# A change to a kernel

A Trainium2 kernel in raw Bass. Each change is traced through the code before it is run; then its result is given, and at the end why.

## The inputs

From the reference program:

~~~python
kernel_name = 'mk_macaron_d1_jaxref_r4_38c966'
~~~

The reference program's inputs, by name, type and shape:

~~~text
L0_attn_x: float32 [4, 512, 512]
L0_attn_w_in: float32 [2560, 512]
L0_attn_w_out: float32 [512, 512]
L0_ffn_switch_w: float32 [8, 262144]
L0_ffn_switch_b: float32 [8]
L0_ffn_w1: float32 [8, 32, 32]
L0_ffn_b1: float32 [8, 32]
L0_ffn_w2: float32 [8, 32, 32]
L0_ffn_b2: float32 [8, 32]
L0_ffn_w3: float32 [512, 512]
L0_ffn_b3: float32 [512]
~~~

## The kernel

This version passes the check below. Parts that the changes do not touch are left out, as marked.

~~~python
from contextlib import ExitStack
import concourse.bass as bass
from concourse import mybir
P = 128
ALU = mybir.AluOpType
ACT = mybir.ActivationFunctionType
AX = mybir.AxisListType
F32 = mybir.dt.float32
F32R = mybir.dt.float32r
BF16 = mybir.dt.bfloat16
B, S, D = 4, 512, 512
NT = S // P
KC = D // P
E, TOPK = 8, 2
HD = 32
HPC = P // HD
CHUNK = 64
ROLES = 5
GUARD = 1e-6
LN_EPS = 1e-5
RMS_EPS = 1.1920928955078125e-07
A_MIN, A_MAX = 0.6, 0.9995
TAKEN = -3e38
FB = HD + 1
RT = 2
RC = HD // RT
PAIR = 2
HALF = PAIR * HD
JOB_Q, JOB_A, JOB_V, JOB_K, JOB_G = range(ROLES)
IN_JOBS = ROLES * KC
H_JOBS = TOPK * KC
class Steps:
    def __init__(self, eng, sem):
        self.eng, self.sem, self.base, self.n = eng, sem, 0, 0
    def mark(self, ins):
        self.n += 1
        ins.then_inc(self.sem, 1)
        return self.base + self.n
    def wait(self, value):
        self.eng.wait_ge(self.sem, value)
    def do(self, ins):
        self.wait(self.mark(ins))
def macaron_kernel(nc, x, w_in, w_out, switch_w, switch_b, w1, b1, w2, b2, w3, b3, out):
    x2_dram = nc.dram_tensor("x2_dram", (B, S, D), F32).ap()
    with ExitStack() as ctx:
        def sb(name, shape, dt=F32, into=ctx):
            return into.enter_context(nc.sbuf_tensor(name, shape, dt))
        def sem(name):
            return ctx.enter_context(nc.semaphore(name))
# ... lines 50 to 157 left out
        def weights(of):
            return dict(sel=of[0:2], w1_hi=of[2], w1_lo=of[3], w2_hi=of[4], w2_lo=of[5])
# ... lines 160 to 167 left out
        def is_late(f):
            return isinstance(f, int) and f >= B
        def ffn_set(f):
            return (late1 if f % 2 else late0) if is_late(f) else ffn0
        def ffn_input(f):
            if isinstance(f, int) and f > B:
                return ((xa1, s_xa1, 16), (x1p, s_xa2, 16), (xa, s_xa, 16 * (B + 1)))[f - B - 1]
            if isinstance(f, int) and f == 0:
                return xa, s_x0, NT - 1
            return xa, s_xa, 16 * f
        def hid_set(f, c):
            return hid1 if is_late(f) and c % 2 else hid0
        banks = [ctx.enter_context(nc.psum_tensor(f"bank{i}", [P, 512], F32)) for i in range(8)]
# ... lines 181 to 187 left out
        SW_PARTS = [1, 1, 4, 4]
# ... lines 189 to 228 left out
        s_t2h = sem("s_t2h")
        s_t2a = sem("s_t2a")
        s_t2v = sem("s_t2v")
# ... lines 232 to 247 left out
        FIRST = ["O0", "O1", "O2", "O3", "W0", "W1", "W2", "W3"]
        ROW = ["A0", "A1", "O0", "O1", "O2", "O3", "A2", "W0", "W1", "W2", "W3", "A3"]
        row_base = len(FIRST)
        last_base = row_base + (B - 1) * len(ROW)
        late_base = last_base + NT
        def bank_of(job, name=None):
            return {"A2": t_bank[0], "last A2": t_bank[0], "last A3": t_bank[1]}.get(name, o_bank[job % 2])
        def job_first(name):
            return FIRST.index(name)
        def job_row(b, name):
            return b * len(ROW) + (row_base + ROW.index(name))
        def job_last(name):
            return last_base + int(name[1])
        def b2_of(f):
            if isinstance(f, int):
                return b2_col[:, f % B:f % B + 1]
            return b2_row[:]
        def job_ffn(f, name):
            if is_late(f):
                return job_late(f, name)
            return job_first(name) if isinstance(f, int) and f == 0 else job_row(f - 1, name)
        def job_late(f, name):
            n, r = int(name[1]), f - B
            if name[0] == "O":
                return late_base + (n if r == 0 else KC + 8 * (r - 1) + 2 * n + 1)
            return late_base + KC + (8 * r + 2 * n if r < B - 1 else 8 * (B - 1) + n)
        EVENTS = [(0, t, 0, B) for t in range(NT)]
        EVENTS += [(1, 0, 0, B - 1), (1, 1, 0, B - 1), (1, 0, B - 1, B), (1, 1, B - 1, B),
                   (1, 2, 0, B - 1), (1, 2, B - 1, B), (1, 3, 0, B - 1), (1, 3, B - 1, B)]
        def event(phase, t, whole):
            return 1 + max(n for n, (p, u, lo, hi) in enumerate(EVENTS) if (p, u) == (phase, t)
                           and (whole or lo == 0))
        def mm3(pe, res, a_hi, a_lo, b_hi, b_lo, start, stop):
            pe.matmul(res, a_hi, b_hi, start=start, stop=False)
            pe.matmul(res, a_hi, b_lo, start=False, stop=False)
            return pe.matmul(res, a_lo, b_hi, start=False, stop=stop)
# ... lines 284 to 286 left out
            def row_of(src, f):
                return src[f].rearrange("(t p) d -> p t d", p=P)
            def chunk_load(src, t, rows):
                dst = xa if t % 2 == 0 else x1p
                sp.dma_start(dst[:, 0:rows], src[0:rows, t * P:(t + 1) * P, :].rearrange("b p d -> p b d")
                             ).then_inc(s_xr[t % 2], 16)
            def first_load(t):
                sp.dma_start(first_chunk[t][:], x[:, t * P:(t + 1) * P, :].rearrange("b p d -> p b d")
                             ).then_inc(s_xc[t], 16)
            def weight_load(t):
                n = E * D // SW_PARTS[t]
                src = switch_w[:, t].rearrange("p d e c -> p (d e c)")
                dst = route_w[:, t].rearrange("p d e c -> p (d e c)")
                for i in range(SW_PARTS[t]):
                    sp.dma_start(dst[:, i * n:(i + 1) * n], src[:, i * n:(i + 1) * n]).then_inc(s_sw[t][i], 16)
# ... lines 302 to 319 left out
            def store_x2(b, t, src, job):
                sp.wait_ge(s_obf, job + 1)
                sp.dma_start(x2_dram[b, t * P:(t + 1) * P, :], src[:, t, :]).then_inc(s_x2, 16)
# ... lines 323 to 357 left out
        def _(pe):
            def route(phase):
                if phase == 1:
                    pe.wait_ge(s_obf, last_base + 1)
                for t in range(NT):
                    if phase == 0 and t == NT - 1:
                        for c in range(KC):
                            t1(0, c, None, False)
                    pe.wait_ge(s_rn, event(phase, t, True))
                    xn = xnw if t % 2 == 0 else xnr
                    for d in range(D // HD):
                        if d % (D // HD // SW_PARTS[t]) == 0:
                            pe.wait_ge(s_sw[t][d // (D // HD // SW_PARTS[t])], 16 * (phase + 1))
                        for j in range(RT):
                            tile = slice(j * B * RC, (j + 1) * B * RC)
                            mm = pe.matmul(o_bank[0][tile, 0:E * RC], xn[:, d * P:(d + 1) * P][:, tile],
                                           route_w[:, t, d, :, j * RC:(j + 1) * RC],
                                           start=(t == 0 and d == 0), stop=(t == NT - 1 and d == D // HD - 1))
                    mm.then_inc(s_rm, 1)
            def logits(phase):
                if phase == 1:
                    pe.wait_ge(s_obf, last_base + 2)
                pe.wait_ge(s_mix, phase + 1)
                pe.matmul(o_bank[1][:, 0:B * E], ones[:], lmix[:].rearrange("p b e -> p (b e)"),
                          start=True, stop=True).then_inc(s_lg, 1)
            def t1(f, c, after_row, after_ffn):
                if c == 0:
                    pe.wait_ge(s_xn, NT * (f + 1))
                if c >= 2:
                    pe.wait_ge(s_xtl, KC * f + c - 1)
                elif after_row is not None:
                    pe.wait_ge(s_mse if c == 0 else s_qn, KC * (after_row + 1))
                elif after_ffn:
                    pe.wait_ge(s_xtl, KC * f - 1 + c)
                for t in range(NT):
                    src = x1[:, t, c * P:(c + 1) * P] if isinstance(f, int) and f == 0 else (
                        xnw[:, t * D + c * P:t * D + (c + 1) * P])
                    tp = pe.transpose(t_bank[c % 2][:, t * P:(t + 1) * P], src, ident[:])
                tp.then_inc(s_t1, 1)
            def hidden(f, c, after_row, after_ffn):
                use = ffn_set(f)
                if c == 0:
                    pe.wait_ge(s_sel[0], f + 1)
                pe.wait_ge(s_t1e, KC * f + c + 1)
                pe.wait_ge(s_xtl, KC * f + c + 1)
                for k in range(PAIR):
                    j = PAIR * c + k
                    if j >= 4:
                        pe.wait_ge(s_gelu, H_JOBS * f + j - 3)
                    elif after_row is not None:
                        pe.wait_ge(s_ina, IN_JOBS * after_row + 17 + j)
                    elif after_ffn:
                        pe.wait_ge(s_gelu, H_JOBS * f - 3 + j)
                half = [slice(k * HALF, (k + 1) * HALF) for k in range(PAIR)]
                dst = [in_bank[(PAIR * c + k) % 4][:] for k in range(PAIR)]
                for k in range(PAIR):
                    pe.matmul(dst[k], use["w1_hi"][half[k], :], use["xt_hi"][half[k], c, :], start=True, stop=False)
                for k in range(PAIR):
                    pe.matmul(dst[k], use["w1_lo"][half[k], :], use["xt_hi"][half[k], c, :], start=False, stop=False)
                for k in range(PAIR):
                    pe.matmul(dst[k], use["w1_hi"][half[k], :], use["xt_lo"][half[k], c, :], start=False,
                              stop=True).then_inc(s_h, 1)
            def bank_free(job):
                pe.wait_ge(s_obf, job - 1)
            def experts_out(f, c, job, bank, first=False):
# ... lines 423 to 433 left out
                    mm = mm3(pe, bank[:], use["w2_hi"][:].rearrange("p j c -> p (j c)")[:, out_cols],
                             use["w2_lo"][:].rearrange("p j c -> p (j c)")[:, out_cols], hi[:, k, :],
                             lo[:, k, :], False, k == PAIR - 1)
                mm.then_inc(s_ob, 1)
            def project(t, bank, a_hi, a_lo, w_hi, w_lo, chunks=range(KC), chunk_wait=lambda k: None):
                tok = slice(t * P, (t + 1) * P)
                for k in chunks:
                    chunk_wait(k)
                    mm = mm3(pe, bank[:], a_hi[:, k, tok], a_lo[:, k, tok], w_hi[:, k, :], w_lo[:, k, :],
                             k == 0, k == KC - 1)
                if chunks[-1] == KC - 1:
                    mm.then_inc(s_ob, 1)
            def w3_tile(f, t, job, bank):
                use = ffn_set(f)
                def z_ready(k):
                    if t == 0:
                        pe.wait_ge(s_obf, job_ffn(f, f"O{k}") + 1)
                bank_free(job)
                project(t, bank, use["z_hi"], use["z_lo"], w3_hi, w3_lo, chunk_wait=z_ready)
            def out_tile(b, t, bank, chunks=range(KC)):
                if t == 0:
                    pe.wait_ge(s_yh, KC * b + chunks[-1] + 1)
                    pe.wait_ge(s_yl, KC * b + chunks[-1] + 1)
                project(t, bank, y_hi, y_lo, wo_hi, wo_lo, chunks)
            def t2(b, t):
                if t == 0:
                    pe.wait_ge(s_gelu, H_JOBS * (b + 1))
                pe.wait_ge(s_xn1, NT * b + t + 1)
                for c in range(KC):
                    tp = pe.transpose(in_bank[t][:, c * P:(c + 1) * P],
                                      xnw[:, t * D + c * P:t * D + (c + 1) * P], ident[:])
                tp.then_inc(s_t2, 1)
            def q_sums(b, c):
                pe.wait_ge(s_sq, KC * b + c + 1)
                if c >= 1:
                    pe.wait_ge(s_mse, KC * b + c)
                for t in range(NT):
                    mm = pe.matmul(t_bank[0][:, t * HPC:(t + 1) * HPC], q_sq[:, t * P:(t + 1) * P],
                                   head_of[:], start=True, stop=True)
                mm.then_inc(s_ms, 1)
            def q_scales(b, c):
                pe.wait_ge(s_rsw, KC * b + c + 1)
                if c >= 1:
                    pe.wait_ge(s_qn, KC * b + c)
                for t in range(NT):
                    mm = pe.transpose(t_bank[1][:, t * P:(t + 1) * P],
                                      rs_wide[:, t].rearrange("p j c -> p (j c)"), ident[:])
                mm.then_inc(s_rst, 1)
            def in_part(b, first):
                for c in range(KC):
                    if first:
                        pe.wait_ge(s_whi, c + 1)
                        pe.wait_ge(s_wlo, (1, 2, 4, 3)[c])
                    for r in range(ROLES):
                        j = ROLES * c + r
                        bank = in_bank[j % 4]
                        if j >= 4:
                            pe.wait_ge(s_ina, IN_JOBS * b + j - 3)
                        if j == 0:
                            pe.wait_ge(s_t2h, NT * (b + 1))
                            for k in range(KC):
                                pe.matmul(bank[:], win_hi[:, c, r, k, :], xh[:, k, :], start=(k == 0), stop=False)
                            pe.wait_ge(s_t2v, NT * (b + 1))
                            for k in range(KC):
                                pe.matmul(bank[:], win_hi[:, c, r, k, :], xl[:, k, :], start=False, stop=False)
                            pe.wait_ge(s_t2a, NT * (b + 1))
                        else:
                            for k in range(KC):
                                pe.matmul(bank[:], win_hi[:, c, r, k, :], xh[:, k, :], start=(k == 0), stop=False)
                                pe.matmul(bank[:], win_hi[:, c, r, k, :], xl[:, k, :], start=False, stop=False)
                                if k == 1 and r == JOB_A:
                                    q_sums(b, c)
                                if k == 1 and r == JOB_K:
                                    q_scales(b, c)
                        for k in range(KC):
                            mm = pe.matmul(bank[:], win_lo[:, c, r, k, :], xbf[:, k, :], start=False,
                                           stop=(k == KC - 1))
                        mm.then_inc(s_in, 1)
            def row_end(b):
                f = b + 1
                def do(name, chunks=range(KC)):
                    job, n = job_row(b, name), int(name[1])
                    bank = bank_of(row_base + ROW.index(name), name)
                    if name[0] == "O":
                        experts_out(f, n, job, bank)
                    elif name[0] == "W":
                        w3_tile(f, n, job, bank)
                    else:
                        if chunks[0] == 0 and bank in o_bank:
                            bank_free(job)
                        if isinstance(b, int) and b == 0 and name == "A0":
                            pe.wait_ge(s_woh, 1)
                            pe.wait_ge(s_wol, 1)
                        out_tile(b, n, bank, chunks)
                for c in range(KC):
                    t1(f, c, b, False)
                    if c < 2:
                        do(f"A{c}", range(KC - 1))
                hidden(f, 0, b, False)
                hidden(f, 1, b, False)
                for name in ("A0", "A1"):
                    do(name, range(KC - 1, KC))
                do("O0")
                hidden(f, 2, b, False)
                do("O1")
                hidden(f, 3, b, False)
                do("O2")
                do("A2", range(2))
                do("O3")
                do("A2", range(2, KC))
                for t in range(NT - 1):
                    do(f"W{t}")
                t2(f, 0)
                do("W3")
                t2(f, 1)
                do("A3", range(2))
                t2(f, 2)
                do("A3", range(2, KC))
                t2(f, 3)
            pe.wait_ge(s_pc, 1)
            route(0)
            logits(0)
            hidden(0, 0, None, False)
            hidden(0, 1, None, False)
            for c in range(KC):
                job = job_first(f"O{c}")
                experts_out(0, c, job, bank_of(job), c < 2)
                if c < 2:
                    hidden(0, c + 2, None, False)
            pe.wait_ge(s_w3h, 1)
            pe.wait_ge(s_w3l, 1)
            for t in range(NT):
                if t == 3:
                    t2(0, 0)
                job = job_first(f"W{t}")
                w3_tile(0, t, job, bank_of(job))
            for t in range(1, NT):
                t2(0, t)
            in_part(0, True)
            row_end(0)
            with pe.Fori(1, B - 1) as b:
                in_part(b, False)
                row_end(b)
            in_part(B - 1, False)
            for chunks in (range(KC - 1), range(KC - 1, KC)):
                for t in range(NT):
                    if chunks[0] == 0:
                        if t < 2:
                            bank_free(job_last(f"A{t}"))
                        else:
                            pe.wait_ge(s_mse if t == 2 else s_qn, KC * B)
                    out_tile(B - 1, t, bank_of(job_last(f"A{t}"), f"last A{t}"), chunks)
            route(1)
            pe.wait_ge(s_obf, late_base)
            for c in range(KC):
                t1(B, c, B - 1, False)
                if c == 1:
                    logits(1)
            hidden(B, 0, B - 1, False)
            hidden(B, 1, B - 1, False)
            for f in range(B, 2 * B):
                for c in range(KC):
                    if f > B:
                        job = job_late(f - 1, f"W{c}")
                        w3_tile(f - 1, c, job, bank_of(job))
                    job = job_late(f, f"O{c}")
                    experts_out(f, c, job, bank_of(job))
                    if c < 2:
                        hidden(f, c + 2, B - 1, f > B)
                    if f + 1 < 2 * B:
                        if c in (1, 2):
                            t1(f + 1, 2 * c - 2, None, True)
                            t1(f + 1, 2 * c - 1, None, True)
                        if c == 3:
                            hidden(f + 1, 0, None, True)
                            hidden(f + 1, 1, None, True)
            for t in range(NT):
                job = job_late(2 * B - 1, f"W{t}")
                w3_tile(2 * B - 1, t, job, bank_of(job))
        @block.scalar
        def _(act):
            def table_loads():
                for n, w in enumerate((w1, w2)):
                    act.dma_start(tab[n][:, 0:HD, :], w.partition_broadcast(HPC)).then_inc(s_small, 16)
                act.dma_start(tab[1][:, HD, :], b1.partition_broadcast(HPC)).then_inc(s_small, 16)
                act.dma_start(b2_tab[:], b2.partition_broadcast(HPC)).then_inc(s_small, 16)
                act.dma_start(b3_half[:], b3.partition_broadcast(P)).then_inc(s_small, 16)
                act.dma_start(sw_bias[:], switch_b.partition_broadcast(P)).then_inc(s_small, 16)
            def load_table(func):
                act.activation(table_out[:], two[:], func)
            def route_exp(phase):
                act.wait_ge(s_sh, phase + 1)
                act.activation(probs[:], lg[:], ACT.Exp).then_inc(s_exp, 1)
            def t1_out(f, c):
                use = ffn_set(f)
                act.wait_ge(s_t1, KC * f + c + 1)
                act.activation(use["xt_hi"][:, c, :], t_bank[c % 2][:], ACT.Copy).then_inc(s_t1e, 1)
            def gelu(f, c):
                if c == 0:
                    act.wait_ge(s_sel[1], f + 1)
                for k in range(TOPK):
                    act.wait_ge(s_h, H_JOBS * f + TOPK * c + k + 1)
                    if is_late(f) or not (isinstance(f, int) and f == 0 and c == 0):
                        bufs = 2 if is_late(f) else 1
                        act.wait_ge(s_hl, H_JOBS * f + TOPK * (c - bufs) + k + 1)
                    act.activation(hid_set(f, c)[0][:, k, :], in_bank[(TOPK * c + k) % 4][:], ACT.Gelu,
                                   bias=ffn_set(f)["sel"][1][:, HD:FB]).then_inc(s_gelu, 1)
            def hidden_hi(f, c, read_job):
                src, hi, _ = hid_set(f, c)
                if read_job is not None:
                    act.wait_ge(s_ob, read_job + 1)
                for k in range(TOPK):
                    act.wait_ge(s_gelu, H_JOBS * f + TOPK * c + k + 1)
                    act.activation(hi[:, k, :], src[:, k, :], ACT.Copy).then_inc(s_hh, 1)
            def z_out(f, c, job):
                act.wait_ge(s_ob, job_ffn(f, f"O{c}") + 1)
                use = ffn_set(f)
                act.activation(use["z_hi"][:, c, :], bank_of(job)[:], ACT.Identity,
                               bias=b2_of(f)).then_inc(s_zh, 1)
            def ffn(f, job, begun):
                t1_out(f, 0)
                t1_out(f, 1)
                begun()
                gelu(f, 0)
                t1_out(f, 2)
                gelu(f, 1)
                t1_out(f, 3)
                for c in range(KC):
                    z_out(f, c, job(f"O{c}"))
                    if c < 2:
                        gelu(f, c + 2)
            def t2_out(b):
                for t in range(NT):
                    act.wait_ge(s_t2, NT * b + t + 1)
                    src = in_bank[t][:].rearrange("p (c s) -> p c s", c=KC)
                    cols = slice(t * P, (t + 1) * P)
                    act.activation(xh[:, :, cols], src, ACT.Copy).then_inc(s_t2h, 1)
                    act.activation(xbf[:, :, cols], src, ACT.Copy).then_inc(s_t2a, 1)
            def y_out(b, c):
                act.wait_ge(s_y, KC * b + c + 1)
                act.activation(y_hi[:, c, :], yt[:], ACT.Copy).then_inc(s_yh, 1)
            def group(b, c):
                def bank(r):
                    act.wait_ge(s_in, IN_JOBS * b + ROLES * c + r + 1)
                    return in_bank[(ROLES * c + r) % 4][:]
                src = bank(JOB_Q)
                if c >= 1:
                    act.wait_ge(s_ms, KC * b + c)
                act.activation(q_sq[:], src, ACT.Square).then_inc(s_sq, 1)
                if c >= 1:
                    act.wait_ge(s_qm, KC * b + c)
                act.activation(qt[:], src, ACT.Copy).then_inc(s_ina, 1)
                act.wait_ge(s_ms, KC * b + c + 1)
                if c >= 1:
                    act.wait_ge(s_rs, KC * b + c)
                act.activation(ms[:], t_bank[0][:, 0:NT * HPC], ACT.Identity, scale=1.0 / HD,
                               bias=rms_eps[:]).then_inc(s_mse, 1)
                src = bank(JOB_A)
                act.activation(decay[:], src, ACT.Sigmoid, bias=two[:]).then_inc(s_ina, 1)
                src = bank(JOB_V)
                if c >= 1:
                    act.wait_ge(s_y, KC * b + c)
                    y_out(b, c - 1)
                act.activation(vt[:], src, ACT.Copy).then_inc(s_ina, 1)
                src = bank(JOB_K)
                act.activation(kt[:], src, ACT.Tanh).then_inc(s_ina, 1)
                src = bank(JOB_G)
                act.activation(gt[:], src, ACT.Sigmoid).then_inc(s_ina, 1)
            def attention(b):
                for c in range(KC):
                    group(b, c)
            def row_ffn(b):
                def begun():
                    y_out(b, KC - 1)
                    load_table(ACT.Gelu)
                ffn(b + 1, lambda name: row_base + ROW.index(name), begun)
                t2_out(b + 1)
                load_table(ACT.Sigmoid)
            def split_in(g):
                act.wait_ge(s_raw[2 + g], 16)
                act.activation(win_hi[:, g].rearrange("p r k n -> p (r k n)"), raw[:, (g + 2) % 3, :],
                               ACT.Copy).then_inc(s_whi, 1)
            def first_ffn():
                for c in range(KC):
                    t1_out(0, c)
                act.wait_ge(s_raw[0], 16)
                act.activation(w3_hi[:], w3_raw[:], ACT.Copy, scale=0.5).then_inc(s_w3h, 1)
                route_exp(0)
                gelu(0, 0)
                gelu(0, 1)
                split_in(0)
                for c in range(KC):
                    z_out(0, c, job_first(f"O{c}"))
                    if c < 2:
                        gelu(0, c + 2)
            table_loads()
            for t in range(1, NT):
                act.wait_ge(s_xc[t], 16)
                if t == 1:
                    act.wait_ge(s_rn, event(0, 0, True))
                act.activation(xa[:, t, :], first_chunk[t][:, 0, :], ACT.Copy).then_inc(s_x0, 1)
            act.wait_ge(s_small, 16 * 6)
            act.activation(b3_half[:], b3_half[:], ACT.Copy, scale=0.5).then_inc(s_b3, 1)
            act.wait_ge(s_pc, 1)
            first_ffn()
            for g in range(1, KC):
                split_in(g)
            t2_out(0)
            load_table(ACT.Sigmoid)
            act.wait_ge(s_raw[1], 16)
            act.activation(wo_hi[:], wo_raw[:], ACT.Copy).then_inc(s_woh, 1)
            act.wait_ge(s_wlo, 3)
            attention(0)
            row_ffn(0)
            with act.Fori(1, B - 1) as b:
                attention(b)
                row_ffn(b)
            attention(B - 1)
            y_out(B - 1, KC - 1)
            for c in range(KC):
                t1_out(B, c)
            route_exp(1)
            for c in range(2):
                gelu(B, c)
                hidden_hi(B, c, None)
            for f in range(B, 2 * B):
                for c in range(KC):
                    z_out(f, c, job_late(f, f"O{c}"))
                    if f + 1 < 2 * B:
                        if c in (1, 2):
                            t1_out(f + 1, 2 * c - 2)
                            t1_out(f + 1, 2 * c - 1)
                        if c == 3:
                            for n in range(2):
# ... lines 768 to 800 left out
            def route_rstd(n):
                _, t, lo, hi = EVENTS[n]
                pool.wait_ge(s_rv, n + 1)
                pool.tensor_tensor(rstd[:, lo:hi, t], mv[:, lo:hi, t, 1], neg_half[:, 0:hi - lo],
                                   ALU.pow).then_inc(s_rp, 1)
            def residual_bias(f, t):
                ap = ffn_input(f)[0][:, t, :]
                pool.wait_ge(s_xn, NT * f + t + 1)
                pool.tensor_tensor(ap, ap, b3_half[:], ALU.add).then_inc(s_xb, 1)
            def ln_rstd(b):
                for t in range(NT):
                    pool.wait_ge(s_v1, NT * b + t + 1)
                    pool.tensor_tensor(rstd1[:, t:t + 1], mv1[:, t, 1:2], neg_half[:, 0:1],
                                       ALU.pow).then_inc(s_p1, 1)
            def group(b, c):
                pool.wait_ge(s_mse, KC * b + c + 1)
                if c >= 1:
                    pool.wait_ge(s_rsw, KC * b + c)
                pool.tensor_tensor(rs[:], ms[:], neg_half[:], ALU.pow).then_inc(s_rs, 1)
                pool.wait_ge(s_rs, KC * b + c + 1)
                if c >= 1:
                    pool.wait_ge(s_rst, KC * b + c)
                pool.tensor_tensor(rs_wide[:].rearrange("p t j c -> p (t j) c"),
                                   rs[:].unsqueeze(2).to_broadcast([P, NT * HPC, HD]),
                                   ones[:, 0:1].unsqueeze(2).to_broadcast([P, NT * HPC, HD]),
                                   ALU.mult).then_inc(s_rsw, 1)
# ... lines 827 to 859 left out
        def _(ve):
            own = Steps(ve, s_ve)
            def route_event(n):
# ... lines 863 to 870 left out
                def src(b):
                    return x1[:, t, :] if lo > 0 else slot[:, b, :]
# ... lines 873 to 877 left out
                own.wait(m)
                ve.tensor_scalar(mv[:, lo:hi, t, 1], mv[:, lo:hi, t, 1], LN_EPS, None, ALU.add).then_inc(s_rv, 1)
                ve.wait_ge(s_rp, n + 1)
                if phase == 0:
# ... lines 882 to 891 left out
                def over_e(ap):
                    return ap.unsqueeze(2).to_broadcast([P, B, E])
# ... lines 894 to 919 left out
            def by_half(phase):
                own.do(ve.tensor_copy(pick_p[0:HALF], pick[0:HALF, :, 0, :]))
                own.do(ve.tensor_copy(pick_p[HALF:P], pick[HALF:P, :, 1, :]))
            def gate(phase):
                ve.wait_ge(s_exp, phase + 1)
                own.do(ve.tensor_reduce(red[:], probs[:], AX.X, ALU.add))
                own.do(ve.reciprocal(red[:], red[:]))
                own.do(ve.tensor_tensor(probs[:], probs[:], red[:].unsqueeze(2).to_broadcast([P, B, E]), ALU.mult))
                m = own.mark(ve.tensor_tensor(pick_g[:], pick_p[:], probs[:], ALU.mult))
                n = own.mark(ve.tensor_tensor(eq[:], pick[:, :, 0, :], pick[:, :, 1, :], ALU.add))
                own.wait(m)
                m = own.mark(ve.tensor_reduce(gate_p[:], pick_g[:], AX.X, ALU.add))
                own.wait(n)
                own.do(ve.tensor_tensor(eq[:], eq[:], probs[:], ALU.mult))
                own.do(ve.tensor_tensor(eq[:], eq[:], b2_tab[:].unsqueeze(1).to_broadcast([P, B, E]), ALU.mult))
                own.do(ve.tensor_reduce(b2_col[:], eq[:], AX.X, ALU.add))
                own.wait(m)
            def select(row, f, n):
                use = ffn_set(f)
                w_diag = use["w_diag"]
                if n == 0:
                    prod, out = use["prod"][:, :, 0:HD, :], use["sel"][0]
                    for k in range(TOPK):
                        m = own.mark(ve.tensor_tensor(
                            prod[:, k], tab[0][:, 0:HD, :],
                            pick[:, bass.ds(row, 1), k, :].to_broadcast([P, HD, E]), ALU.mult))
                    own.wait(m)
                    for k in range(TOPK):
                        m = own.mark(ve.tensor_reduce(out[:, k, :], prod[:, k], AX.X, ALU.add))
                    own.wait(m)
                    for k in range(TOPK):
                        m = own.mark(ve.tensor_tensor(
                            w_diag[:, k], out[:, k, :].unsqueeze(1).to_broadcast([P, PAIR, HD]),
                            pair_of[:].unsqueeze(2).to_broadcast([P, PAIR, HD]), ALU.mult))
                    own.wait(m)
                    full = w_diag[:].rearrange("p k j c -> p (k j c)")
                    hi, lo = use["w1_hi"][:], use["w1_lo"][:]
                else:
                    prod, out = use["prod"][:, 0], use["sel"][1]
                    own.do(ve.tensor_tensor(prod, tab[1][:], pick_p[:, bass.ds(row, 1), :].to_broadcast([P, FB, E]),
                                            ALU.mult))
                    own.do(ve.tensor_reduce(out[:], prod, AX.X, ALU.add))
                    own.do(ve.scalar_tensor_tensor(
                        out=w_diag[:, 0], in0=out[:, 0:HD].unsqueeze(1).to_broadcast([P, PAIR, HD]),
                        scalar=gate_p[:, bass.ds(row, 1)], in1=pair_of[:].unsqueeze(2).to_broadcast([P, PAIR, HD]),
                        op0=ALU.mult, op1=ALU.mult))
                    if is_late(f):
                        ve.wait_ge(s_pad, 2)
                    full = w_diag[:, 0].rearrange("p j c -> p (j c)")
                    hi, lo = use["w2_hi"][:, 1, :], use["w2_lo"][:, 1, :]
                    if not isinstance(f, int):
                        own.mark(ve.tensor_copy(b2_row[:], b2_col[:, bass.ds(row, 1)]))
                own.do(ve.tensor_copy(hi, full))
                ve.tensor_tensor(lo, full, hi, ALU.subtract).then_inc(s_sel[n], 1)
                ve.wait_ge(s_sel[n], f + 1)
            def normalise(f, row):
                src, *loaded = ffn_input(f)
                ve.wait_ge(*loaded)
                for t in range(NT):
                    ve.tensor_scalar(xnw[:, t * D:(t + 1) * D], src[:, t, :], mv[:, bass.ds(row, 1), t, 0],
                                     rstd[:, bass.ds(row, 1), t], ALU.subtract, ALU.mult).then_inc(s_xn, 1)
            def split_hidden(f, c, read_job):
                src, hi, lo = hid_set(f, c)
                for k in range(TOPK):
                    ve.wait_ge(s_gelu, H_JOBS * f + TOPK * c + k + 1)
                    if k == 0 and read_job is not None:
                        ve.wait_ge(s_ob, read_job + 1)
                    own.do(ve.tensor_copy(hi[:, k, :], src[:, k, :]))
                    ve.tensor_tensor(lo[:, k, :], src[:, k, :], hi[:, k, :], ALU.subtract).then_inc(s_hl, 1)
            def hidden_lo(f, c):
                src, hi, lo = hid_set(f, c)
                for k in range(TOPK):
                    ve.wait_ge(s_hh, H_JOBS * (f - B) + TOPK * c + k + 1)
                    ve.tensor_tensor(lo[:, k, :], src[:, k, :], hi[:, k, :], ALU.subtract).then_inc(s_hl, 1)
            def xt_split(f, c):
                ve.wait_ge(s_t1e, KC * f + c + 1)
                use = ffn_set(f)
                ve.tensor_tensor(use["xt_lo"][:, c, :], t_bank[c % 2][:], use["xt_hi"][:, c, :],
                                 ALU.subtract).then_inc(s_xtl, 1)
            def z_split(f, c, bank):
                use = ffn_set(f)
                ve.wait_ge(s_zh, KC * f + c + 1)
                ve.scalar_tensor_tensor(out=use["z_lo"][:, c, :], in0=bank[:], scalar=b2_of(f),
                                        in1=use["z_hi"][:, c, :], op0=ALU.add, op1=ALU.subtract).then_inc(s_obf, 1)
            def w3_add(f, t, job, bank):
                ve.wait_ge(s_xb, NT * f + t + 1)
                ve.wait_ge(s_ob, job + 1)
                ve.tensor_tensor(x1[:, t, :], bank[:], ffn_input(f)[0][:, t, :],
                                 ALU.add).then_inc(s_obf, 1)
            def norm1(f, t):
                ve.wait_ge(s_p1, NT * f + t + 1)
                ve.tensor_scalar(xnw[:, t * D:(t + 1) * D], x1[:, t, :], mv1[:, t, 0:1], rstd1[:, t:t + 1],
                                 ALU.subtract, ALU.mult).then_inc(s_xn1, 1)
            def w3_norm(f, t, job, bank):
                w3_add(f, t, job, bank)
                ve.wait_ge(s_obf, job + 1)
                m = own.mark(ve.bn_stats(stats[:, t, :], x1[:, t, :]))
                own.wait(m)
                if t >= 1:
                    norm1(f, t - 1)
                else:
                    ve.tensor_copy(fence[:], neg_half[:, 0:1])
                own.do(ve.bn_aggr(mv1[:, t, :], stats[:, t, :]))
                ve.tensor_scalar(mv1[:, t, 1:2], mv1[:, t, 1:2], LN_EPS, None, ALU.add).then_inc(s_v1, 1)
                if t == NT - 1:
                    t2_lo(f, 0)
                    norm1(f, t)
                    for u in range(1, NT):
                        t2_lo(f, u)
            def out_add(t, job, bank, src, dst):
                ve.wait_ge(s_ob, job + 1)
                ve.tensor_tensor(dst[:, t, :], src[:, t, :], bank[:], ALU.add).then_inc(s_obf, 1)
            def t2_lo(b, t):
                ve.wait_ge(s_t2a, NT * b + t + 1)
                cols = slice(t * P, (t + 1) * P)
                ve.tensor_tensor(xl[:, :, cols], in_bank[t][:].rearrange("p (c s) -> p c s", c=KC),
                                 xh[:, :, cols], ALU.subtract).then_inc(s_t2v, 1)
            def group(b, c):
                job = IN_JOBS * b + ROLES * c
                ve.wait_ge(s_ina, job + JOB_A + 1)
                own.do(ve.tensor_scalar(decay[:], decay[:], A_MIN, A_MAX, ALU.max, ALU.min))
                first = decay[:].rearrange("p (n s) -> p n s", s=CHUNK)[:, :, 0:1]
                own.do(ve.tensor_scalar(starts[:].rearrange("p (n s) -> p n s", s=CHUNK)[:, :, 0:1], first,
                                        1.0 / GUARD, None, ALU.mult))
                pref_done = own.mark(ve.tensor_tensor_scan(pref[:], decay[:], starts[:], 0.0, ALU.mult, ALU.max))
                ve.wait_ge(s_rst, KC * b + c + 1)
                ve.tensor_tensor(qt[:], qt[:], t_bank[1][:], ALU.mult).then_inc(s_qn, 1)
                ve.wait_ge(s_ina, job + JOB_K + 1)
                own.do(ve.tensor_tensor(kt[:], kt[:], vt[:], ALU.mult))
                own.wait(pref_done)
                own.do(ve.scalar_tensor_tensor(out=pref[:], in0=pref[:], scalar=1.0, in1=kt[:],
                                               op0=ALU.min, op1=ALU.mult))
                own.do(ve.tensor_tensor_scan(kt[:], decay[:], pref[:], 0.0, ALU.mult, ALU.add))
                ve.wait_ge(s_qn, KC * b + c + 1)
                ve.tensor_tensor(yt[:], qt[:], kt[:], ALU.mult).then_inc(s_qm, 1)
                ve.wait_ge(s_qm, KC * b + c + 1)
                own.do(ve.tensor_tensor(yt[:], yt[:], vt[:], ALU.subtract))
                ve.wait_ge(s_ina, job + JOB_G + 1)
                own.do(ve.tensor_tensor(yt[:], yt[:], gt[:], ALU.mult))
                ve.tensor_tensor(yt[:], yt[:], vt[:], ALU.add).then_inc(s_y, 1)
            def y_low(b, c):
                ve.wait_ge(s_yh, KC * b + c + 1)
                ve.tensor_tensor(y_lo[:, c, :], yt[:], y_hi[:, c, :], ALU.subtract).then_inc(s_yl, 1)
            def split_in(g):
                ve.wait_ge(s_whi, g + 1)
                ve.tensor_tensor(win_lo[:, g].rearrange("p r k n -> p (r k n)"), raw[:, (g + 2) % 3, :],
                                 win_hi[:, g].rearrange("p r k n -> p (r k n)"), ALU.subtract).then_inc(s_wlo, 1)
            def attention(b, before):
                for c in range(KC):
                    group(b, c)
                    before(c)
                    y_low(b, c)
            ve.wait_ge(s_pc, 1)
            for n in range(NT):
                route_event(n)
            for c in range(KC):
                xt_split(0, c)
            ve.wait_ge(s_small, 16 * 6)
            choose(0)
            select(0, 0, 0)
            by_half(0)
            gate(0)
            select(0, 0, 1)
            ve.wait_ge(s_w3h, 1)
            ve.scalar_tensor_tensor(out=w3_lo[:], in0=w3_raw[:], scalar=0.5, in1=w3_hi[:], op0=ALU.mult,
                                    op1=ALU.subtract).then_inc(s_w3l, 1)
            split_hidden(0, 0, None)
            for c in range(KC):
                job = job_first(f"O{c}")
                if c < KC - 1:
                    split_hidden(0, c + 1, job)
                z_split(0, c, bank_of(job))
            split_in(0)
            for t in range(NT):
                job = job_first(f"W{t}")
                w3_norm(0, t, job, bank_of(job))
            split_in(1)
            split_in(3)
            own.do(ve.memset(starts[:], 0.0))
            def row(b, weights=False):
                def before(c):
                    if weights and c == 0:
                        split_in(2)
                    if weights and c == 1:
                        ve.wait_ge(s_woh, 1)
                        ve.tensor_tensor(wo_lo[:], wo_raw[:], wo_hi[:], ALU.subtract).then_inc(s_wol, 1)
                    if c == 0:
                        select(b + 1, b + 1, 0)
                        select(b + 1, b + 1, 1)
                    if c == 1:
                        normalise(b + 1, b + 1)
                    if c == KC - 1:
                        xt_split(b + 1, 0)
                        xt_split(b + 1, 1)
                attention(b, before)
                split_hidden(b + 1, 0, None)
                xt_split(b + 1, 2)
                for name in ROW:
                    job, n = job_row(b, name), int(name[1])
                    bank = bank_of(row_base + ROW.index(name), name)
                    if name[0] == "O":
                        if n < KC - 1:
                            split_hidden(b + 1, n + 1, job)
                        if n == 0:
                            xt_split(b + 1, 3)
                        z_split(b + 1, n, bank)
                        if n == 1:
                            own.do(ve.tensor_copy(x1p[:, NT - 1, :], x1[:, NT - 1, :]))
                    elif name[0] == "W":
                        w3_norm(b + 1, n, job, bank)
                    elif n < NT - 1:
                        out_add(n, job, bank, x1, x1p)
                    else:
                        out_add(n, job, bank, x1p, x1p)
            row(0, True)
            base = own.base + own.n
            with ve.Fori(1, B - 1) as b:
                own.base, own.n = base + (b - 1) * VE_ROW_STEPS, 0
                row(b)
                assert own.n == VE_ROW_STEPS, own.n
            own.base, own.n = base + (B - 2) * VE_ROW_STEPS, 0
            def early(c):
                if c in (1, 2):
                    route_event(NT + c - 1)
            attention(B - 1, early)
            for t in range(NT):
                out_add(t, job_last(f"A{t}"), bank_of(job_last(f"A{t}"), f"last A{t}"), x1, x1)
                if t < 2:
                    ve.wait_ge(s_obf, job_last(f"A{t}") + 1)
                    route_event(NT + 2 + t)
            ve.wait_ge(s_obf, late_base)
            for n in range(NT + 4, len(EVENTS)):
                route_event(n)
            ve.wait_ge(s_rm, 2 * NT - 1)
            normalise(B, 0)
            choose(1)
            for c in range(KC):
                xt_split(B, c)
            select(0, B, 0)
            by_half(1)
            gate(1)
            select(0, B, 1)
            hidden_lo(B, 0)
            hidden_lo(B, 1)
            normalise(B + 1, 1)
            for f in range(B, 2 * B):
                for c in range(KC):
                    if f > B:
                        job = job_late(f - 1, f"W{c}")
                        if f > B + 1:
                            ve.wait_ge(s_out[c], 16 * (f - B - 1))
                        elif c == 0:
                            ve.wait_ge(s_x2, 16 * NT * B)
                        w3_add(f - 1, c, job, bank_of(job))
                    if f + 1 < 2 * B:
                        if c == 0 and f > B:
                            ve.wait_ge(s_t1, KC * (f + 1))
                            normalise(f + 1, f + 1 - B)
                        if c in (1, 2):
                            select(f + 1 - B, f + 1, c - 1)
                    z_split(f, c, bank_of(job_late(f, f"O{c}")))
                    if f + 1 < 2 * B:
                        if c in (1, 2):
                            xt_split(f + 1, 2 * c - 2)
                            xt_split(f + 1, 2 * c - 1)
                        if c == 3:
                            hidden_lo(f + 1, 0)
                            hidden_lo(f + 1, 1)
                    if c < 2:
                        hidden_lo(f, c + 2)
            for t in range(NT):
                job = job_late(2 * B - 1, f"W{t}")
                ve.wait_ge(s_out[t], 16 * (B - 1))
                w3_add(2 * B - 1, t, job, bank_of(job))
VE_ROW_STEPS = 61
def kernel(**inputs):
    import numpy as np
    import concourse.bacc as bacc
    from concourse.bass_utils import run_bass_kernel_spmd
    a = {k.replace("L0_attn_", "").replace("L0_ffn_", ""): np.asarray(v) for k, v in inputs.items()}
    w_in = a["w_in"].reshape(5, KC, P, KC, P)[[0, 3, 2, 1, 4]].transpose(1, 4, 0, 3, 2)
    arrays = {
        "x": a["x"],
        "w_in": w_in.reshape(KC, P, ROLES * KC * P),
        "w_out": a["w_out"].T.reshape(KC, P, D).transpose(1, 0, 2),
        "switch_w": a["switch_w"].reshape(E, NT, P, D // HD, HD).transpose(2, 1, 3, 0, 4),
        "switch_b": a["switch_b"],
        "w1": a["w1"].transpose(2, 1, 0),
        "b1": a["b1"].T,
        "w2": a["w2"].transpose(2, 1, 0),
        "b2": a["b2"].T,
        "w3": a["w3"].T.reshape(KC, P, D).transpose(1, 0, 2),
        "b3": a["b3"],
    }
    nc = bacc.Bacc("TRN2", target_bir_lowering=False, num_devices=1)
    feed, args = {}, []
    for name, arr in arrays.items():
        arr = np.ascontiguousarray(arr)
        feed[f"in_{name}"] = arr
        args.append(nc.dram_tensor(f"in_{name}", arr.shape, mybir.dt.from_np(arr.dtype), kind="ExternalInput").ap())
    args.append(nc.dram_tensor("out_0", (B, S, D), F32, kind="ExternalOutput").ap())
    macaron_kernel(nc, *args)
    r = run_bass_kernel_spmd(nc, [feed], core_ids=[0])
    return r.results[0]["out_0"]
~~~

## The check

Each version is built for the chip and then run in the instruction-level simulator with its race detector on. The run must end, and the outputs must be finite and agree with the reference within bounds. A version can fail by a data race, a semaphore race, a deadlock, NaN or inf, wrong values, a read of memory that it has not written, or a refusal by the build. The simulator fills memory that was never written with NaN and refuses most reads of bytes that still belong to an earlier tile.

## Change 1, to the kernel above

~~~diff
--- before.py
+++ after.py
@@ -525,14 +525,15 @@
                             pe.wait_ge(s_woh, 1)
                             pe.wait_ge(s_wol, 1)
                         out_tile(b, n, bank, chunks)
-                for c in range(KC):
+                for c in range(2):
                     t1(f, c, b, False)
-                    if c < 2:
-                        do(f"A{c}", range(KC - 1))
+                    do(f"A{c}", range(KC - 1))
+                t1(f, 2, b, False)
                 hidden(f, 0, b, False)
-                hidden(f, 1, b, False)
                 for name in ("A0", "A1"):
                     do(name, range(KC - 1, KC))
+                t1(f, 3, b, False)
+                hidden(f, 1, b, False)
                 do("O0")
                 hidden(f, 2, b, False)
                 do("O1")
@@ -546,9 +547,9 @@
                 t2(f, 0)
                 do("W3")
                 t2(f, 1)
-                do("A3", range(2))
+                do("A3", range(KC - 1))
                 t2(f, 2)
-                do("A3", range(2, KC))
+                do("A3", range(KC - 1, KC))
                 t2(f, 3)
             pe.wait_ge(s_pc, 1)
             route(0)
@@ -654,10 +655,10 @@
                 t1_out(f, 0)
                 t1_out(f, 1)
                 begun()
+                t1_out(f, 2)
                 gelu(f, 0)
-                t1_out(f, 2)
+                t1_out(f, 3)
                 gelu(f, 1)
-                t1_out(f, 3)
                 for c in range(KC):
                     z_out(f, c, job(f"O{c}"))
                     if c < 2:
@@ -1011,18 +1012,20 @@
                 ve.tensor_scalar(xnw[:, t * D:(t + 1) * D], x1[:, t, :], mv1[:, t, 0:1], rstd1[:, t:t + 1],
                                  ALU.subtract, ALU.mult).then_inc(s_xn1, 1)
             def w3_norm(f, t, job, bank):
+                if t == NT - 1:
+                    t2_lo(f, 0)
                 w3_add(f, t, job, bank)
                 ve.wait_ge(s_obf, job + 1)
                 m = own.mark(ve.bn_stats(stats[:, t, :], x1[:, t, :]))
                 own.wait(m)
-                if t >= 1:
+                if 1 <= t < NT - 1:
                     norm1(f, t - 1)
                 else:
                     ve.tensor_copy(fence[:], neg_half[:, 0:1])
                 own.do(ve.bn_aggr(mv1[:, t, :], stats[:, t, :]))
                 ve.tensor_scalar(mv1[:, t, 1:2], mv1[:, t, 1:2], LN_EPS, None, ALU.add).then_inc(s_v1, 1)
                 if t == NT - 1:
-                    t2_lo(f, 0)
+                    norm1(f, t - 1)
                     norm1(f, t)
                     for u in range(1, NT):
                         t2_lo(f, u)
@@ -1110,10 +1113,8 @@
                         normalise(b + 1, b + 1)
                     if c == KC - 1:
                         xt_split(b + 1, 0)
-                        xt_split(b + 1, 1)
                 attention(b, before)
-                split_hidden(b + 1, 0, None)
-                xt_split(b + 1, 2)
+                xt_split(b + 1, 1)
                 for name in ROW:
                     job, n = job_row(b, name), int(name[1])
                     bank = bank_of(row_base + ROW.index(name), name)
@@ -1129,6 +1130,10 @@
                         w3_norm(b + 1, n, job, bank)
                     elif n < NT - 1:
                         out_add(n, job, bank, x1, x1p)
+                        if n == 0:
+                            split_hidden(b + 1, 0, None)
+                        if n == 1:
+                            xt_split(b + 1, 2)
                     else:
                         out_add(n, job, bank, x1p, x1p)
             row(0, True)
~~~

### Trace

1. The hunks, in order.
 - PE `row_end`: `t1(f,2)` still precedes `hidden(f,0)`. `t1(f,3)` and `hidden(f,1)` now follow the last chunks of A0 and A1. Touched: t_bank 0/1, in_bank 0..3, s_t1, s_h.
 - PE A3 is split as chunks 0..2 and 3, instead of 0..1 and 2..3.
 - ACT `ffn`: `t1_out(f,2)` precedes gelu 0 and `t1_out(f,3)` precedes gelu 1. Touched: s_t1e, s_gelu.
 - DVE `w3_norm`, t=3: `t2_lo(f,0)` comes before `w3_add`, a fence copy replaces `norm1(f,2)`, and `norm1(f,2)` runs after the s_v1 increment.
 - DVE `row`: `xt_split(1)` comes after `y_low(b,3)`, `split_hidden(0)` after A0's add, and `xt_split(2)` after A1's add.

2. PE, start of row_end with b=0, f=1. `t1(1,0)` waits `s_mse` 4. A0 chunks 0..2 wait `s_yh` and `s_yl` at 3, met by `y_low(0,2)`, which DVE issues before `group(0,3)`. `t1(1,1)` waits `s_qn` 4. A1 follows. `t1(1,2)` waits `s_xtl` at 4+2-1 = 5, the increment of `xt_split(1,0)`. DVE issues that in `before(3)`, ahead of `y_low(0,3)`, and it needs only `s_t1e` 5, which ACT raises first in `ffn`. Nothing circular here.

3. Does A0's last chunk wait on something now behind PE? It needs `s_yh` 4 and `s_yl` 4. ACT runs `t1_out(1,0)`, `t1_out(1,1)`, then `y_out(0,3)`; both t1 jobs are already issued on PE. DVE runs `xt_split(1,0)` and then `y_low(0,3)`. Before it PE has only `hidden(1,0)`, needing `s_t1e` 5, `s_xtl` 5 and `s_ina` 17 and 18. All of these arrive without A0.

4. `t1(1,3)` waits `s_xtl` 6. `xt_split(1,1)` follows `y_low(0,3)` on DVE and needs `s_t1e` 6, already raised. `hidden(1,1)` waits `s_t1e` 6, `s_xtl` 6, and `s_ina` 19 and 20 for in_bank 2 and 3. These come from group 3's last evacuations.

5. ACT: `t1_out(1,2)` waits `s_t1` 7, from PE's third t1, issued before `hidden(1,0)`. `gelu(1,0)` waits `s_h` 9 and 10, and `s_hl` 8*1-2+1 = 7 and then 8, from FFN 0. `t1_out(1,3)` waits `s_t1` 8. `gelu(1,1)` waits `s_hl` 9 and 10, from `split_hidden(1,0)`, which sits after A0's `out_add` on DVE. That add waits on A0's `s_ob`, and PE raises it before `t1(1,3)`. The chain is A0, add, split, gelu 1, with no return edge to A0.

6. DVE after A1: `out_add` A1, then `xt_split(1,2)` with `s_t1e` 7, which ACT raises before gelu 0. At O0, `split_hidden(1,1,job)` needs `s_gelu` 11 and 12 and O0's `s_ob`. The interior of `experts_out` is partly left out. Its visible inputs are the w2 weights, hidden pair 0 and the o_bank, and pair 0's split follows only A0. A `bank_free(O0)` value of job-1 would be met by A0's add. `hidden(1,2)` waits `s_t1e` 7, `s_xtl` 7, and `s_gelu` 9 and 10. `hidden(1,3)` waits `s_xtl` 8, from `xt_split(1,3)`, which precedes `z_split(1,0)`. All are met.

7. PSUM reuse. t_bank[0] gets `t1(1,2)` only after `s_xtl` 5, so both ACT's copy and DVE's subtraction of chunk 0 are over. t_bank[1] gets `t1(1,3)` after `s_xtl` 6. A2 overwrites t_bank[0] without `bank_free`. Does it catch `xt_split(1,2)`? No: `hidden(1,2)` waited `s_xtl` 7 before O2. ACT and DVE never read one t_bank chunk together, since DVE waits `s_t1e`. The PSUM page's collision rule is therefore kept.

8. Accumulation groups interleave: A0 in o_bank[0] stays open through t1 to t_bank, A1 in o_bank[1] and `hidden(1,0)` in in_bank 0 and 1. Each sits in its own bank, so a start flag clears no other group's bits, by the Trainium skill's PSUM zero region.

9. A3: `range(KC-1)` contains k=0, giving start. `range(3,4)` contains k=3, giving stop and the `s_ob` increment. A3's bank index is 8+11 = 19, so o_bank[1]; W2 is 17, the same bank. `bank_free` waits `s_obf` job-1, which includes W2. W3 uses o_bank[0]. `t2(f,2)` between the parts writes in_bank[2]. y_hi and y_lo were complete at A0's last chunk.

10. `w3_norm` t=3: `t2_lo(f,0)` waits `s_t2a` 4f+1. PE issues `t2(f,0)` before W3, in `row_end` and in the first FFN (`if t == 3: t2(0,0)`). It needs `s_xn1` 4f+1 from `norm1(f,0)`, issued in `w3_norm` t=1, and `s_gelu` 8(f+1). ACT reaches `t2_out` after z_out 3, which has no tie to W3. In rows this cannot cycle.

11. In FFN 0, ACT stands at `split_in(1..3)` before `t2_out(0)`, waiting `s_raw[3..5]`. DVE now holds `w3_add(0,3)` until those loads land. Slot 2 is reused by g=3, and DVE's `split_in(0)` precedes every `w3_norm`, so that release comes in time. The loads' own waits are in left-out lines. A wait there on W3's `s_obf` would close a cycle, but no printed line shows one. Before the change, `t2_lo(0,0)` already preceded DVE's `split_in(1)`, so the loads cannot need that.

12. `norm1` timing. `t2(f,1)` waits `s_xn1` 4f+2, from `norm1(f,1)` in `w3_norm` t=2. `t2(f,2)` needs 4f+3, now after W3's add and s_v1; PE issues W3 and A3's first part before it. A3's first part needs only W2's add. `norm1(f,2)` waits `s_p1` 4f+3, produced from `s_v1` 4f+3, raised at t=2. Pool's next step for t=3 uses the s_v1 increment that precedes both norms.

13. in_bank[0] reuse: `in_part` j=0 starts with `s_t2h` 4(b+1), before it waits `s_t2v`. Can it overwrite the bank under `t2_lo(f,0)`? That count requires `t2(f,3)`, hence `norm1(f,3)`. On strict-FIFO DVE that norm comes later than `t2_lo(f,0)`, with own waits between them. Banks 1..3 are written after the `s_t2v` wait.

14. Same-engine hazards. The VectorE page warns that a following read may be stale without a semaphore. `bn_aggr` reads stats after `own.wait(m)`; the fence copy writes only `fence`, read by no printed line. `norm1(f,2)` reads `mv1[:,2,0:1]`, settled in the earlier call, and rstd1 behind `s_p1`. A0's and A1's `out_add` and the moved splits share no bytes.

15. Step counts: `split_hidden(.,0)` still makes two `own.do` calls once per row. The fence is not marked, and `xt_split` and `norm1` use other semaphores. `VE_ROW_STEPS` 61 holds.

16. WAR on hidden buffers: `split_hidden(f,0,None)` now runs later than before, so FFN f-1's matmuls on hi and lo are further behind. xt chunks 2 and 3 are written by ACT long after FFN f-1's hidden matmuls, which W and A jobs followed.

17. Weighing: no printed chain closes into a cycle, and every bank overwrite has its wait. The riskiest new access is `t2_lo(f,0)` ahead of W3's add, closed by PE's `t2(f, 0)` before `do("W3")`. The residual doubt is the left-out raw loads for FFN 0, where a deadlock would show first. The forecast is that the version passes.

Verdict before the run: it passes the check (chance of passing: 87 in 100).

### Result

The version passed the check. It also gave the right result on a Trainium2 chip.

## Why change 1 passed

A near version failed with a data race:

~~~text
PsumBankConflict: PSUM bank conflict (core 0): PE WRITE(bank0) and the earlier DVE READ(bank0) both use PSUM bank 0, partitions 0-31, and nothing orders them: the earlier instruction is DVE instruction #144 and engine PE is only synchronized with DVE instructions through #143.
Prior Instruction I-4157 : DVE TensorTensor wait:S[s_t2a]>=1 out=[dt.float32r@xl_set:[[2048, 128], [512, 4], [1, 128]]] in=[dt.float32@bank0_set:[[512, 128], [1, 512]], dt.float32r@xh_set:[[2048, 128], [512, 4], [1, 128]]] op=AluOpType.subtract  update:S[s_t2v]++1
[cut]
~~~

From that version to this one:

~~~diff
--- before.py
+++ after.py
@@ -1013,4 +1013,6 @@
                                  ALU.subtract, ALU.mult).then_inc(s_xn1, 1)
             def w3_norm(f, t, job, bank):
+                if t == NT - 1:
+                    t2_lo(f, 0)
                 w3_add(f, t, job, bank)
                 ve.wait_ge(s_obf, job + 1)
@@ -1026,5 +1028,5 @@
                     norm1(f, t - 1)
                     norm1(f, t)
-                    for u in range(NT):
+                    for u in range(1, NT):
                         t2_lo(f, u)
             def out_add(t, job, bank, src, dst):
~~~

The easiest place to break is in_bank[0] at the start of `in_part`. PE writes it at j == 0 after `pe.wait_ge(s_t2h, NT * (b + 1))`, before any wait on `s_t2v`. `s_t2h` is raised by ACT, so that wait alone does not cover DVE's subtraction `t2_lo(f, 0)`, which reads the same bank.

What covers it is DVE's program order. `t2(b, 3)` waits `s_xn1` at NT * b + 4, the increment of `norm1(f, 3)`. This version issues `t2_lo(f, 0)` at the head of `w3_norm` for t == NT - 1, ahead of that norm. The order also rests on ScalarE/VectorE queues being strict FIFO (the PSUM page).

The near version ran `norm1(f, t)` first and then `for u in range(NT)`. Its message names a DVE TensorTensor that waits `s_t2a` >= 1, reads bank0 and writes xl_set, so `t2_lo(0, 0)`. PE was synchronized only through #143, likely `norm1(0, 3)`, and the read is #144. The PE write is cut from the message, and is likely the first matmul of `in_part(0)`.

Banks 1 to 3 are first written after the `s_t2v` wait. The early call does not deadlock, because PE issues `t2(f, 0)` before W3. The bank × quadrant rule is from the PSUM page and the message; the missing order is from the code.

The trace in hindsight. Step 13 decided it: it asked whether j=0 can overwrite in_bank[0] and closed on `norm1(f,3)` following `t2_lo(f,0)`, the very order the near version lacked. Step 10 closed the deadlock side for the rows.

Step 3 is false in "Before it PE has only `hidden(1,0)`": A1's first part and `t1(1,2)` also stand there, and `hidden(1,0)` waits `s_sel[0]` at 2 as well. The outcome is unaffected, since step 2 met the `t1(1,2)` wait and `select` runs in `before(0)`.

Step 11 rested on left-out load lines and step 6 on the left-out part of `experts_out`; the pass settles that neither hangs.

To carry over. When a subtraction that reads a PSUM bank is moved among norms on one queue, check which increment the bank's next writer actually waits for, and that the read is issued before the instruction that raises it.
